# Per-batch conditional MLP with residual and layer normalisation, split-precision matmuls

A Trainium2 kernel in raw Bass, and a series of changes to it. Each change is traced through the code, then its result is given.

For each of 16 batches the kernel reads a condition and runs one of three MLPs (`NR`, `TSR`, `SR`) or none, adds the input and normalises each row. Every operand of the MLP matmuls is split into a high and a low `fp32r` part, and three products are summed in PSUM; the low weights `w_lo` are written over the raw weights `w_raw` in the same SBUF bytes. TensorE multiplies, Activation applies Gelu and scales rows, Vector makes low parts and row statistics, Pool splits most weights, adds biases and computes `rstd`, and the sync queue issues most of the loads and stores. Ordering between engines is by hand-placed semaphores: `take` waits for a count and subtracts it, while plain `wait_ge` leaves the count standing. Batch 0 and the last batch have their own code on some engines, with most of the batches between in `Fori` loops.

## The reference

~~~python
import numpy as np
import jax
import jax.numpy as jnp
def _softmax(x, axis=-1):
    return jax.nn.softmax(x, axis=axis)
def _gelu(x):
    return jax.nn.gelu(x, approximate=True)
def _silu(x):
    return jax.nn.silu(x)
def _sigmoid(x):
    return jax.nn.sigmoid(x)
def _layernorm(x, axis=-1, eps=1e-05):
    m = jnp.mean(x, axis=axis, keepdims=True)
    v = jnp.var(x, axis=axis, keepdims=True)
    return (x - m) / jnp.sqrt(v + eps)
def _scatter_add(tgt, idx, src, axis=0):
    return tgt.at[idx].add(src)
def _segment_sum(src, seg, n):
    return jax.ops.segment_sum(src, seg, n)
kernel_name = 'mk_cond_seq_d1_seqx_r2_a484a7'
def setup_inputs(seed: int=0):
    np.random.seed(seed)
    _w = jnp.asarray
    def _rec_inputs():
        import jax
        import jax.numpy as jnp
        _rk = jax.random.key(seed)
        x = -7.109e-05 + 0.9999 * jax.random.normal(jax.random.fold_in(_rk, 1), (16, 512, 512), jnp.float32)
        _lenS = 512 - jax.random.randint(jax.random.fold_in(_rk, 7), (16,), 0, max(1, 512 // 4) + 1, jnp.int32)
        _lenS2 = 512 - jax.random.randint(jax.random.fold_in(_rk, 8), (16,), 0, max(1, 512 // 4) + 1, jnp.int32)
        itok_B_0_2 = jax.random.randint(jax.random.fold_in(_rk, 11), (16,), 0, 3, jnp.int32)
        return (x, itok_B_0_2)
    x, itok_B_0_2 = _rec_inputs()
    def _L0_cond_setup():
        import jax, jax.numpy as jnp
        import numpy as np
        H = 512
        EPS = 1e-05
        def _gelu(x):
            return jax.nn.gelu(x, approximate=False)
        key = jax.random.key(seed)
        ks = jax.random.split(key, 16)
        s = 1.0 / np.sqrt(H)
        inp = {'x': jax.random.normal(ks[0], (64, 512, H), dtype=jnp.float32), 'condition': jax.random.randint(ks[1], (64,), 0, 3), 'w1_nr': jax.random.normal(ks[2], (H, H), dtype=jnp.float32) * s, 'b1_nr': jnp.zeros((H,), dtype=jnp.float32), 'w2_nr': jax.random.normal(ks[3], (H, H), dtype=jnp.float32) * s, 'b2_nr': jnp.zeros((H,), dtype=jnp.float32), 'w1_tsr': jax.random.normal(ks[4], (H, H), dtype=jnp.float32) * s, 'b1_tsr': jnp.zeros((H,), dtype=jnp.float32), 'w2_tsr': jax.random.normal(ks[5], (H, H), dtype=jnp.float32) * s, 'b2_tsr': jnp.zeros((H,), dtype=jnp.float32), 'w1_sr': jax.random.normal(ks[6], (H, 2 * H), dtype=jnp.float32) * s, 'b1_sr': jnp.zeros((2 * H,), dtype=jnp.float32), 'w2_sr': jax.random.normal(ks[7], (2 * H, H), dtype=jnp.float32) * (1.0 / np.sqrt(2 * H)), 'b2_sr': jnp.zeros((H,), dtype=jnp.float32), 'w3_sr': jax.random.normal(ks[8], (H, H), dtype=jnp.float32) * s, 'b3_sr': jnp.zeros((H,), dtype=jnp.float32), 'gamma': jnp.ones((H,), dtype=jnp.float32), 'beta': jnp.zeros((H,), dtype=jnp.float32)}
        return inp
    _L0_cond_all = _L0_cond_setup()
    _L0_cond_in = {k: v for k, v in _L0_cond_all.items() if k in ('w1_nr', 'b1_nr', 'w2_nr', 'b2_nr', 'w1_tsr', 'b1_tsr', 'w2_tsr', 'b2_tsr', 'w1_sr', 'b1_sr', 'w2_sr', 'b2_sr', 'w3_sr', 'b3_sr', 'gamma', 'beta')}
    del _L0_cond_all
    return {'x': x, 'itok_B_0_2': itok_B_0_2, 'L0_cond_w1_nr': _L0_cond_in['w1_nr'], 'L0_cond_b1_nr': _L0_cond_in['b1_nr'], 'L0_cond_w2_nr': _L0_cond_in['w2_nr'], 'L0_cond_b2_nr': _L0_cond_in['b2_nr'], 'L0_cond_w1_tsr': _L0_cond_in['w1_tsr'], 'L0_cond_b1_tsr': _L0_cond_in['b1_tsr'], 'L0_cond_w2_tsr': _L0_cond_in['w2_tsr'], 'L0_cond_b2_tsr': _L0_cond_in['b2_tsr'], 'L0_cond_w1_sr': _L0_cond_in['w1_sr'], 'L0_cond_b1_sr': _L0_cond_in['b1_sr'], 'L0_cond_w2_sr': _L0_cond_in['w2_sr'], 'L0_cond_b2_sr': _L0_cond_in['b2_sr'], 'L0_cond_w3_sr': _L0_cond_in['w3_sr'], 'L0_cond_b3_sr': _L0_cond_in['b3_sr'], 'L0_cond_gamma': _L0_cond_in['gamma'], 'L0_cond_beta': _L0_cond_in['beta']}
def reference(x, itok_B_0_2, L0_cond_w1_nr, L0_cond_b1_nr, L0_cond_w2_nr, L0_cond_b2_nr, L0_cond_w1_tsr, L0_cond_b1_tsr, L0_cond_w2_tsr, L0_cond_b2_tsr, L0_cond_w1_sr, L0_cond_b1_sr, L0_cond_w2_sr, L0_cond_b2_sr, L0_cond_w3_sr, L0_cond_b3_sr, L0_cond_gamma, L0_cond_beta):
    import jax
    import jax.numpy as jnp
    def _L0_cond_ref(x, condition, w1_nr, b1_nr, w2_nr, b2_nr, w1_tsr, b1_tsr, w2_tsr, b2_tsr, w1_sr, b1_sr, w2_sr, b2_sr, w3_sr, b3_sr, gamma, beta):
        import jax, jax.numpy as jnp
        import numpy as np
        H = 512
        EPS = 1e-05
        def _gelu(x):
            return jax.nn.gelu(x, approximate=False)
        out_nr = _gelu(jnp.einsum('bth,hk->btk', x, w1_nr) + b1_nr)
        out_nr = jnp.einsum('bth,hk->btk', out_nr, w2_nr) + b2_nr
        out_tsr = _gelu(jnp.einsum('bth,hk->btk', x, w1_tsr) + b1_tsr)
        out_tsr = jnp.einsum('bth,hk->btk', out_tsr, w2_tsr) + b2_tsr
        h = _gelu(jnp.einsum('bth,hk->btk', x, w1_sr) + b1_sr)
        h = _gelu(jnp.einsum('bth,hk->btk', h, w2_sr) + b2_sr)
        out_sr = jnp.einsum('bth,hk->btk', h, w3_sr) + b3_sr
        c = condition[:, None, None]
        out = jnp.where(c == 0, out_nr, jnp.where(c == 1, out_tsr, jnp.where(c == 2, out_sr, jnp.zeros_like(x))))
        y = x + out
        mu = jnp.mean(y, axis=-1, keepdims=True)
        var = jnp.mean((y - mu) ** 2, axis=-1, keepdims=True)
        return (y - mu) * jax.lax.rsqrt(var + EPS) * gamma + beta
    x = _L0_cond_ref(x, itok_B_0_2, L0_cond_w1_nr, L0_cond_b1_nr, L0_cond_w2_nr, L0_cond_b2_nr, L0_cond_w1_tsr, L0_cond_b1_tsr, L0_cond_w2_tsr, L0_cond_b2_tsr, L0_cond_w1_sr, L0_cond_b1_sr, L0_cond_w2_sr, L0_cond_b2_sr, L0_cond_w3_sr, L0_cond_b3_sr, L0_cond_gamma, L0_cond_beta)
    return x
_drawn_inputs = setup_inputs
def setup_inputs(seed=0):
    import zlib
    import numpy as np
    out = dict(_drawn_inputs(seed))
    spreads = {'L0_cond_b1_nr': (0.0, 0.1),
     'L0_cond_b2_nr': (0.0, 0.1),
     'L0_cond_b1_tsr': (0.0, 0.332),
     'L0_cond_b2_tsr': (0.0, 0.1),
     'L0_cond_b1_sr': (0.0, 0.319),
     'L0_cond_b2_sr': (0.0, 0.1),
     'L0_cond_b3_sr': (0.0, 0.1),
     'L0_cond_gamma': (1.0, 0.2),
     'L0_cond_beta': (0.0, 0.1)}
    factors = {}
    for name, (base, spread) in spreads.items():
        noise = np.random.default_rng([zlib.crc32(name.encode()), seed]).standard_normal(out[name].shape)
        drawn = base * np.exp(spread * noise) if base else spread * noise
        out[name] = jnp.asarray(drawn.astype(out[name].dtype))
    for name, factor in factors.items():
        out[name] = (out[name] * factor).astype(out[name].dtype)
    return out
~~~

## The kernel

This version passes the check below.

~~~python
from contextlib import ExitStack
import concourse.bass as bass
from concourse import mybir
P = 128
NBATCH = 16
T = 512
H = 512
HC = H // P
TT = T // P
EPS = 1e-5
NR, TSR, SR, NONE = 0, 1, 2, 3
W1, W2, W3 = {NR: 0, SR: 8, TSR: 28}, {NR: 4, SR: 16, TSR: 32}, {SR: 24}
N_WCHUNK = 36
PAIRS = {"nr": (0, 4), "sr1": (4, 4), "sr2": (8, 4), "sr3": (12, 2), "tsr": (14, 4)}
B1, B2 = {NR: 0, TSR: 4, SR: 8}, {SR: 16}
N_BCOL = 20
R_GAMMA, R_BETA, N_ROW = 3, 4, 5
POOL_FIRST = [("sr1", 0), ("sr1", 1)]
POOL_SR = [("sr2", 0), ("sr1", 2), ("sr1", 3), ("sr2", 1), ("sr2", 2), ("sr2", 3), ("sr3", 0), ("sr3", 1)]
POOL_TSR = [("tsr", n) for n in range(4)]
POOL_ALL = POOL_SR + POOL_TSR
ORDER = ([(0, 0), (0, 1), (1, 0), (1, 1), (2, 0), (3, 0), (2, 1), (3, 1)] +
         [(j, t) for t in (2, 3) for j in range(4)])
ORDER_SR = [(j, t) for j in range(2) for t in range(TT)] + [(j, t) for t in range(TT) for j in (2, 3)]
FINISHED_BY_OTHERS_END = TT - 1
N_WARM, N_WARM_SHORT = 9, 3
def conditional_mlp(nc, x, x_t, cond, weights, bias_cols, rows, out):
    fp32, fp32r, i32 = mybir.dt.float32, mybir.dt.float32r, mybir.dt.int32
    ALU, ACT = mybir.AluOpType, mybir.ActivationFunctionType
    ctx = ExitStack()
    with ctx:
        def sb(name, shape, dt=fp32):
            return ctx.enter_context(nc.sbuf_tensor(name, shape, dt))
        def sem(name):
            return ctx.enter_context(nc.semaphore(name))
        w_place = (nc.sbuf_base + 31) // 32 * 32
        sb("w_slab", [P, N_WCHUNK, H])
        w_raw = nc.alloc_sbuf_tensor_at("w_raw", [P, N_WCHUNK, H], fp32, offset=w_place)
        w_lo = nc.alloc_sbuf_tensor_at("w_lo", [P, N_WCHUNK, H], fp32r, offset=w_place)
        w_hi = sb("w_hi", [P, N_WCHUNK, H], fp32r)
        stage = sb("stage", [P, 2, 2, T])
        x_hi = sb("x_hi", [P, HC, T], fp32r)
        x_lo = sb("x_lo", [P, HC, T], fp32r)
        g_hi = sb("g_hi", [P, 4, T], fp32r)
        g_lo = sb("g_lo", [P, 4, T], fp32r)
        y = sb("y", [P, TT, H])
        row = sb("row", [P, N_ROW, H])
        bcol = sb("bcol", [P, N_BCOL])
        cond_sb = sb("cond_sb", [1, NBATCH + 1], i32)
        bn = sb("bn", [P, TT, 6])
        mv = sb("mv", [P, TT, 2])
        var_eps = sb("var_eps", [P, TT])
        rstd = sb("rstd", [P, TT])
        power = sb("power", [P, TT])
        unused = sb("unused", [1, 1])
        bank = [ctx.enter_context(nc.psum_tensor(f"bank{i}", [P, 512], fp32)) for i in range(8)]
        g_hi32 = g_hi[:, :, :].bitcast(fp32)
        ones = nc.const_aps.tensor(1.0, [P, 512], mybir.dt.bfloat16)
        x_hi32 = x_hi[:, :, :].bitcast(fp32)
        w_hi32 = w_hi[:, :, :].bitcast(fp32)
        s_cond, s_pad = sem("s_cond"), sem("s_pad")
        s_const = sem("s_const")
        s_rows = sem("s_rows")
        s_power = sem("s_power")
        s_x_piece = [sem(f"s_x_piece{c}") for c in range(2)]
        s_w_piece = [sem(f"s_w_piece{c}") for c in range(2)]
        s_loaded = {(g, n): sem(f"s_loaded_{g}_{n}") for g, (_, count) in PAIRS.items()
                    for n in range(1 if g == "nr" else 0, count)}
        s_full = [sem(f"s_full{f}") for f in range(2)]
        s_stage = [sem(f"s_stage{f}") for f in range(2)]
        s_hi = sem("s_hi")
        s_first, s_first_w, s_nr = sem("s_first"), sem("s_first_w"), sem("s_nr")
        s_split = {g: sem(f"s_split_{g}") for g in ("sr1", "sr2", "sr3", "tsr")}
        s_x01, s_x23 = sem("s_x01"), sem("s_x23")
        s_h, s_g, s_gs = sem("s_h"), sem("s_g"), sem("s_gs")
        s_y, s_acc = sem("s_y"), sem("s_acc")
        s_row = [sem(f"s_x_row{t}") for t in range(TT)]
        s_xb, s_ev, s_bn, s_mv = sem("s_xb"), sem("s_ev"), sem("s_bn"), sem("s_mv")
        s_moments, s_eps, s_var = sem("s_moments"), sem("s_eps"), sem("s_var")
        s_own = sem("s_own")
        s_rstd, s_rstd_end = sem("s_rstd"), sem("s_rstd_end")
        s_v, s_v_end = sem("s_v"), sem("s_v_end")
        s_n = sem("s_n")
        s_fin, s_fin_end = sem("s_fin"), [sem(f"s_fin_end{h}") for h in range(2)]
        s_out = [sem(f"s_out{t}") for t in range(TT)]
        def take(eng, s, n=1):
            eng.wait_ge(s, n)
            eng.sem_inc(s, -n)
        def dispatch(eng, c, body):
            with eng.If_cmp(c, NR, "IS_EQ"):
                body(NR)
            with eng.Else():
                with eng.If_cmp(c, SR, "IS_EQ"):
                    body(SR)
                with eng.Else():
                    with eng.If_cmp(c, TSR, "IS_EQ"):
                        body(TSR)
                    with eng.Else():
                        body(NONE)
        def first_condition(eng):
            eng.wait_ge(s_cond, 16)
            eng.wait_ge(s_pad, 1)
            c = eng.alloc_register(f"condition_{eng.engine.name}")
            eng.reg_load(c, cond_sb[0:1, 0:1])
            return c
        def batch(eng, c, b, step):
            def read_next():
                nxt = cond_sb[0:1, b + 1:b + 2] if isinstance(b, int) else cond_sb[0:1, bass.ds(b + 1, 1)]
                eng.reg_load(c, nxt)
            dispatch(eng, c, lambda kind: step(kind, read_next))
        def n_hidden(kind):
            return {NR: 4, TSR: 4, SR: 8, NONE: 0}[kind]
        def hidden_bank(kind, j):
            if kind != SR:
                return j
            return (3, 2)[j] if j < 2 else 4 + (j - 2) % 4
        def pair(item):
            group, n = item
            first = 2 * (PAIRS[group][0] + n)
            return slice(first, first + 2)
        halves = [slice(0, H // 2), slice(H // 2, H)]
        out_end = [out.rearrange("b (p c) h -> b p c h", c=TT)[NBATCH - 1, :, TT - 1, h] for h in halves]
        y_end = [y[:, TT - 1, h] for h in halves]
        block = ctx.enter_context(nc.Block())
        @block.sync
        def _(eng):
            x_rows = x.rearrange("b (p c) h -> b p c h", c=TT)
            out_rows = out.rearrange("b (p c) h -> b p c h", c=TT)
            x_halves = x_t.rearrange("b f p n -> (b f) p n")
            def load_pair(item):
                group, n = item
                eng.dma_start(w_raw[:, pair(item), :], weights[PAIRS[group][0] + n].rearrange("p (c n) -> p c n", c=2)
                              ).then_inc(s_loaded[item], 16)
            def tile_of(dram, b, t):
                return dram[bass.ds(b, 1), :, t, :].rearrange("a p h -> p (a h)")
            def store(b, t):
                take(eng, s_fin)
                eng.dma_start(tile_of(out_rows, b, t), y[:, t, :]).then_inc(s_out[t], 16)
            def load_row(b, t):
                eng.dma_start(y[:, t, :], tile_of(x_rows, b, t)).then_inc(s_row[t], 16)
            def load_x(half, f):
                eng.dma_start(stage[:, f, :, :], half.rearrange("p (c n) -> p c n", c=2)).then_inc(s_full[f], 16)
            for c in range(2):
                n = slice(c * T, c * T + T)
                eng.dma_start(stage[:, 0, c, :], x_halves[0][:, n]).then_inc(s_x_piece[c], 16)
                eng.dma_start(w_raw[:, c, :], weights[0][:, n]).then_inc(s_w_piece[c], 16)
            load_x(x_halves[1], 1)
            load_pair(("nr", 1))
            eng.dma_start(bcol[:, :], bias_cols).then_inc(s_const, 16)
            for item in [("nr", 2), ("nr", 3)] + POOL_FIRST:
                load_pair(item)
            eng.dma_start(row[:, :, :].rearrange("p r h -> p (r h)"), rows.rearrange("r h -> (r h)").partition_broadcast(P)
                          ).then_inc(s_rows, 16)
            for f in range(2):
                take(eng, s_stage[f])
                load_x(x_halves[2 + f], f)
            for t in range(TT):
                load_row(0, t)
            landed = POOL_FIRST + POOL_ALL
            for item in POOL_ALL:
                eng.wait_ge(s_loaded[landed[landed.index(item) - 2]], 16)
                load_pair(item)
            def step(b, last=False):
                if not last:
                    for f in range(2):
                        take(eng, s_stage[f])
                        load_x(x_halves[bass.ds(b * 2 + (2 + f), 1), :, :].rearrange("a p n -> p (a n)"), f)
                def reload(t):
                    take(eng, s_out[t], 16)
                    load_row(b, t)
                for t in range(TT):
                    store(b - 1, t)
                    if t >= 2:
                        reload(t - 2)
                reload(2)
                reload(3)
            with eng.Fori(1, NBATCH - 1) as b:
                step(b)
            step(NBATCH - 1, True)
            for t in range(TT - 1):
                store(NBATCH - 1, t)
            take(eng, s_fin_end[0])
            eng.dma_start(out_end[0], y_end[0]).then_inc(s_out[TT - 1], 16)
            for t in range(TT):
                take(eng, s_out[t], 32 if t == TT - 1 else 16)
        @block.tensor
        def _(eng):
            def product(dst, a_hi, a_lo, b_hi, b_lo, first, final):
                eng.matmul(dst, a_hi, b_hi, start=first, stop=False)
                eng.matmul(dst, a_hi, b_lo, start=False, stop=False)
                return eng.matmul(dst, a_lo, b_hi, start=False, stop=final)
            def layer1(kind, j):
                dst, n = bank[hidden_bank(kind, j)][:, :], bass.ts(j % HC, P)
                for c in range(HC):
                    w = W1[kind] + HC * (j // HC) + c
                    if kind == SR and j == 0 and c % 2 == 0:
                        eng.wait_ge(s_split["sr1"], 1 + c // 2)
                    sums = product(dst, w_hi[:, w, n], w_lo[:, w, n], x_hi[:, c, :], x_lo[:, c, :], c == 0, c == HC - 1)
                sums.then_inc(s_h, 1)
            def layer2_sr(j, i):
                w, n = W2[SR] + j, bass.ts(i, P)
                return product(bank[i][:, :], w_hi[:, w, n], w_lo[:, w, n], g_hi[:, j % 4, :], g_lo[:, j % 4, :], j == 0, j == 7)
            def last_layer(w, order, claim):
                seen = 0
                for j, t in order:
                    if j == seen:
                        take(eng, s_gs)
                        seen += 1
                    if claim and j == 0:
                        take(eng, s_acc)
                    n = bass.ts(t, P)
                    sums = product(bank[4 + t][:, :], g_hi[:, j, n], g_lo[:, j, n], w_hi[:, w + j, :], w_lo[:, w + j, :],
                                   j == 0, j == HC - 1)
                    if j == HC - 1:
                        sums.then_inc(s_y, 1)
            def x_taken(f):
                eng.sem_inc(s_stage[f], 1)
            def part(j, c, which):
                dst, n, w = bank[j][:, :], bass.ts(j, P), W1[NR] + c
                a, b = (w_lo if which == 2 else w_hi), (x_lo if which == 1 else x_hi)
                return eng.matmul(dst, a[:, w, n], b[:, c, :], start=c == 0 and which == 0, stop=c == HC - 1 and which == 2)
            def step(kind, read_next):
                if kind == NR:
                    take(eng, s_x01, 1)
                    for c in range(2):
                        eng.wait_ge(s_first, c + 1)
                        eng.wait_ge(s_first_w, c + 1)
                        for which in range(3):
                            if which == 1:
                                if c == 0:
                                    eng.wait_ge(s_nr, 1)
                                else:
                                    take(eng, s_x01, 1)
                                    x_taken(0)
                            if which == 2:
                                eng.wait_ge(s_nr, 2 + c)
                            for j in range(HC):
                                part(j, c, which)
                        if c == 0:
                            read_next()
                    take(eng, s_x23, 1)
                    for c in (2, 3):
                        if c == 3:
                            take(eng, s_x23, 1)
                            x_taken(1)
                        eng.wait_ge(s_first, 3 + c)
                        if c == 2:
                            eng.wait_ge(s_nr, 4)
                        for j in range(2):
                            part(j, c, 0)
                            part(j, c, 1)
                        eng.wait_ge(s_nr, 3 + c)
                        for j in range(2):
                            sums = part(j, c, 2)
                            if c == 3:
                                sums.then_inc(s_h, 1)
                    for j in (2, 3):
                        for c in (2, 3):
                            for which in range(3):
                                sums = part(j, c, which)
                        sums.then_inc(s_h, 1)
                    eng.wait_ge(s_nr, 8)
                    last_layer(W2[kind], ORDER, claim=True)
                    return
                take(eng, s_x01, 2)
                x_taken(0)
                take(eng, s_x23, 2)
                x_taken(1)
                if kind == NONE:
                    read_next()
                    return
                if kind == TSR:
                    eng.wait_ge(s_split["tsr"], 4)
                    for j in range(HC):
                        layer1(kind, j)
                        if j == 0:
                            read_next()
                    last_layer(W2[kind], ORDER, claim=True)
                    return
                for j in range(4):
                    if j >= 2:
                        take(eng, s_acc)
                    layer1(kind, j)
                    if j == 0:
                        read_next()
                for first in (0, 2, 4):
                    eng.wait_ge(s_split["sr2"], first // 2 + 1)
                    for j in (first, first + 1):
                        if j != 1:
                            take(eng, s_gs)
                        for i in range(HC):
                            if j == 0 and i == 2:
                                take(eng, s_gs)
                            layer2_sr(j, i)
                    if first < 4:
                        for j in (first + 4, first + 5):
                            if j < 6:
                                take(eng, s_acc)
                            eng.wait_ge(s_split["sr1"], 4)
                            layer1(kind, j)
                eng.wait_ge(s_split["sr2"], 4)
                take(eng, s_gs, 2)
                for i in range(HC):
                    layer2_sr(6, i)
                    layer2_sr(7, i).then_inc(s_h, 1)
                eng.wait_ge(s_split["sr3"], 2)
                last_layer(W3[SR], ORDER_SR, claim=False)
            for _ in range(N_WARM):
                eng.matmul(bank[7][:, :], ones[:, 0:P], ones, start=True, stop=True)
            for _ in range(N_WARM_SHORT):
                eng.matmul(bank[7][:, 0:P], ones[:, 0:P], ones[:, 0:P], start=True, stop=True)
            eng.sem_inc(s_acc, 4)
            eng.sem_inc(s_x01, 1)
            eng.sem_inc(s_x23, 1)
            cond_of = first_condition(eng)
            def kinds(b):
                def read_next():
                    eng.reg_load(cond_of, cond_sb[0:1, bass.ds(b + 1, 1)])
                def body(kind):
                    with nc.body(f"tensor_kind_{kind}", valid_engines=[eng.engine]):
                        ahead = eng.mark_branch_hint_location()
                        step(kind, read_next)
                        eng.br("tensor_kinds_end").branch_hint(ahead)
                def test(kind, otherwise):
                    eng.br_cmp(cond_of, kind, on_true=f"tensor_kind_{kind}", on_false=otherwise, comp_op="IS_EQ")
                test(NR, "tensor_not_nr")
                body(NR)
                with nc.body("tensor_not_nr", valid_engines=[eng.engine]):
                    test(SR, "tensor_not_sr")
                body(SR)
                with nc.body("tensor_not_sr", valid_engines=[eng.engine]):
                    test(TSR, f"tensor_kind_{NONE}")
                body(TSR)
                body(NONE)
                nc.switch_bb("tensor_kinds_end")
            with eng.Fori(0, NBATCH) as b:
                kinds(b)
        @block.scalar
        def _(eng):
            def gelu(psum, slot, col, landed=1):
                if landed:
                    take(eng, s_h, landed)
                b = bcol[:, col:col + 1]
                eng.activation(g_hi[:, slot, :], psum, ACT.Gelu, bias=b)
                eng.activation(psum, psum, ACT.Gelu, bias=b).then_inc(s_g, 1)
            def split_x(f):
                take(eng, s_full[f], 16)
                eng.copy(x_hi[:, 2 * f:2 * f + 2, :], stage[:, f, :, :]).then_inc(s_hi, 1)
            def body(kind, read_next, last):
                for j in range(n_hidden(kind)):
                    gelu(bank[hidden_bank(kind, j)][:, :], j % 4, B1[kind] + j)
                read_next()
                if kind == SR:
                    for i in range(HC):
                        gelu(bank[i][:, :], i, B2[SR] + i, (1, 1, 2, 0)[i])
                if not last:
                    split_x(0)
                    split_x(1)
                for t in range(FINISHED_BY_OTHERS_END if last else TT):
                    take(eng, s_v)
                    if kind != NONE:
                        eng.sem_inc(s_acc, 1)
                    take(eng, s_rstd)
                    eng.activation(y[:, t, :], y[:, t, :], ACT.Copy, scale=rstd[:, t:t + 1]).then_inc(s_n, 1)
            eng.dma_start(cond_sb[:, 0:NBATCH], cond.rearrange("(a b) -> a b", a=1)).then_inc(s_cond, 16)
            eng.wait_ge(s_power, 1)
            eng.activation(unused[0:1, :], power[0:1, 0:1], ACT.Gelu)
            def hi(dst, src, landed):
                eng.wait_ge(landed, 16)
                eng.copy(dst, src).then_inc(s_first, 1)
            for c in range(2):
                hi(x_hi[:, c, :], stage[:, 0, c, :], s_x_piece[c])
            for c in (2, 3):
                hi(x_hi[:, c, :], stage[:, 1, c - 2, :], s_full[1])
            eng.sem_inc(s_full[1], -16)
            for c in (2, 3):
                hi(w_hi[:, c, :], w_raw[:, c, :], s_loaded["nr", 1])
            for n in (2, 3):
                hi(w_hi[:, pair(("nr", n)), :], w_raw[:, pair(("nr", n)), :], s_loaded["nr", n])
            eng.wait_ge(s_const, 16)
            cond_of = first_condition(eng)
            with eng.Fori(0, NBATCH - 1) as b:
                batch(eng, cond_of, b, lambda kind, read_next: body(kind, read_next, False))
            batch(eng, cond_of, NBATCH - 1, lambda kind, read_next: body(kind, read_next, True))
            take(eng, s_fin_end[1])
            eng.dma_start(out_end[1], y_end[1]).then_inc(s_out[TT - 1], 16)
        @block.vector
        def _(eng):
            def lo_chunk(psum, slot):
                take(eng, s_g)
                eng.tensor_tensor(g_lo[:, slot, :], psum, g_hi32[:, slot, :], ALU.subtract).then_inc(s_gs, 1)
            def split_x(f, done, n):
                c = slice(2 * f, 2 * f + 2)
                take(eng, s_hi)
                eng.tensor_tensor(x_lo[:, c, :], stage[:, f, :, :], x_hi32[:, c, :], ALU.subtract).then_inc(done, n)
            def made_in(kind, t):
                return y[:, t, :] if kind == NONE else bank[4 + t][:, :]
            def residual(kind, t):
                take(eng, s_xb)
                if kind != NONE:
                    take(eng, s_y)
                    eng.tensor_tensor(bank[4 + t][:, :], bank[4 + t][:, :], y[:, t, :], ALU.add).then_inc(s_ev, 1)
            def stats(kind, t):
                if kind != NONE:
                    take(eng, s_ev)
                eng.bn_stats(bn[:, t, :], made_in(kind, t)).then_inc(s_bn, 1)
            def moments(kind, t):
                take(eng, s_bn)
                eng.bn_aggr(mv[:, t, :], bn[:, t, :]).then_inc(s_mv, 1)
            def centre(kind, t, done=s_v):
                eng.scalar_tensor_tensor(out=y[:, t, :], in0=made_in(kind, t), scalar=mv[:, t, 0:1], in1=row[:, R_GAMMA, :],
                                         op0=ALU.subtract, op1=ALU.mult).then_inc(done, 1)
            def variance(t, n=1):
                take(eng, s_mv, n)
                eng.tensor_scalar(var_eps[:, t:t + n], mv[:, t:t + n, 1], EPS, None, ALU.add).then_inc(s_var, n)
            def finish(t):
                take(eng, s_v_end)
                take(eng, s_rstd_end)
                for h in range(2):
                    eng.scalar_tensor_tensor(out=y_end[h], in0=y_end[h], scalar=rstd[:, t:t + 1], in1=row[:, R_BETA, halves[h]],
                                             op0=ALU.mult, op1=ALU.add).then_inc(s_fin_end[h], 1)
            def hidden(kind):
                for j in range(n_hidden(kind)):
                    lo_chunk(bank[hidden_bank(kind, j)][:, :], j % 4)
                if kind == SR:
                    for i in range(HC):
                        lo_chunk(bank[i][:, :], i)
            def body(kind, read_next):
                read_next()
                hidden(kind)
                split_x(0, s_x01, 2)
                split_x(1, s_x23, 2)
                eng.wait_ge(s_rows, 16)
                for t in range(0, TT, 2):
                    residual(kind, t)
                    residual(kind, t + 1)
                    stats(kind, t)
                    stats(kind, t + 1)
                    moments(kind, t)
                    moments(kind, t + 1)
                    if t == 0:
                        take(eng, s_mv, 2)
                        eng.sem_inc(s_moments, 2)
                    else:
                        variance(t, 2)
                    centre(kind, t)
                    centre(kind, t + 1)
            def body_end(kind, read_next):
                hidden(kind)
                residual(kind, 0)
                stats(kind, 0)
                residual(kind, 1)
                moments(kind, 0)
                stats(kind, 1)
                variance(0)
                centre(kind, 0)
                moments(kind, 1)
                residual(kind, 2)
                variance(1)
                centre(kind, 1)
                stats(kind, 2)
                moments(kind, 2)
                variance(2)
                centre(kind, 2)
                residual(kind, 3)
                stats(kind, 3)
                moments(kind, 3)
                variance(3)
                centre(kind, 3, s_v_end)
                finish(TT - 1)
            eng.memset(cond_sb[0:1, NBATCH:NBATCH + 1], 0).then_inc(s_pad, 1)
            def lo(dst, raw, hi32, n_first, done):
                if n_first:
                    eng.wait_ge(s_first, n_first)
                eng.tensor_tensor(dst, raw, hi32, ALU.subtract).then_inc(done, 1)
            def x_low(c, n_first, done):
                lo(x_lo[:, c, :], stage[:, c // 2, c % 2, :], x_hi32[:, c, :], n_first, done)
            def w_low(c, n_first):
                lo(w_lo[:, c, :], w_raw[:, c, :], w_hi32[:, c, :], n_first, s_nr)
            for c in range(2):
                eng.wait_ge(s_w_piece[c], 16)
                eng.tensor_copy(w_hi[:, c, :], w_raw[:, c, :]).then_inc(s_first_w, 1)
                x_low(c, c + 1, (s_nr, s_x01)[c])
                eng.wait_ge(s_first_w, c + 1)
                w_low(c, 0)
            x_low(2, 3, s_nr)
            x_low(3, 4, s_x23)
            w_low(2, 5)
            w_low(3, 6)
            for n in (2, 3):
                w_low(pair(("nr", n)), 5 + n)
            cond_of = first_condition(eng)
            with eng.Fori(0, NBATCH - 1) as b:
                batch(eng, cond_of, b, body)
            batch(eng, cond_of, NBATCH - 1, body_end)
        @block.gpsimd
        def _(eng):
            def split_hi(item):
                c = pair(item)
                eng.wait_ge(s_loaded[item], 16)
                eng.tensor_scalar(w_hi[:, c, :], w_raw[:, c, :], 1.0, 0.0, ALU.mult, ALU.add).then_inc(s_own, 1)
            def split_lo(item):
                c = pair(item)
                take(eng, s_own)
                eng.tensor_tensor(w_lo[:, c, :], w_raw[:, c, :], w_hi32[:, c, :], ALU.subtract).then_inc(s_split[item[0]], 1)
            def split(item):
                split_hi(item)
                split_lo(item)
            def split_lo_chunk(item, c):
                if c == 0:
                    take(eng, s_own)
                n = pair(item).start + c
                lo = eng.tensor_tensor(w_lo[:, n, :], w_raw[:, n, :], w_hi32[:, n, :], ALU.subtract)
                if c == 1:
                    lo.then_inc(s_split[item[0]], 1)
            def add_bias(kind, tiles=range(TT)):
                for t in tiles:
                    take(eng, s_row[t], 16)
                    if kind == NONE:
                        eng.sem_inc(s_xb, 1)
                    else:
                        eng.tensor_tensor(y[:, t, :], y[:, t, :], row[:, kind, :], ALU.add).then_inc(s_xb, 1)
            def deviations(t, n):
                if t == 0:
                    take(eng, s_moments, n)
                    eng.tensor_scalar(var_eps[:, t:t + n], mv[:, t:t + n, 1], EPS, None, ALU.add).then_inc(s_eps, n)
                    take(eng, s_eps, n)
                else:
                    take(eng, s_var, n)
                eng.tensor_tensor(rstd[:, t:t + n], var_eps[:, t:t + n], power[:, t:t + n], ALU.pow).then_inc(s_rstd, n)
            def deviation_end(t, done=s_rstd):
                take(eng, s_var)
                eng.tensor_tensor(rstd[:, t:t + 1], var_eps[:, t:t + 1], power[:, t:t + 1], ALU.pow).then_inc(done, 1)
            def shift(t):
                take(eng, s_n)
                eng.tensor_tensor(y[:, t, :], y[:, t, :], row[:, R_BETA, :], ALU.add).then_inc(s_fin, 1)
            def deviations_of_all():
                for t in (0, 2):
                    deviations(t, 2)
            def shift_all():
                for t in range(TT):
                    shift(t)
            def bias(kind, read_next):
                read_next()
                add_bias(kind)
            def bias_end(kind, read_next):
                add_bias(kind)
            eng.memset(power[:, :], -0.5).then_inc(s_power, 1)
            eng.wait_ge(s_power, 1)
            split(POOL_FIRST[0])
            split_hi(POOL_FIRST[1])
            split_lo_chunk(POOL_FIRST[1], 0)
            eng.wait_ge(s_rows, 16)
            cond_of = first_condition(eng)
            cond_of_0 = eng.alloc_register("first_condition_Pool")
            eng.reg_load(cond_of_0, cond_sb[0:1, 0:1])
            def first(kind, read_next):
                read_next()
                if kind == SR:
                    split_lo_chunk(POOL_FIRST[1], 1)
                    add_bias(kind)
                else:
                    add_bias(kind, (0, 1))
                    split_lo_chunk(POOL_FIRST[1], 1)
                    add_bias(kind, (2, 3))
                if kind == NR:
                    deviations(0, 2)
                    split_hi(POOL_SR[0])
                    deviations(2, 2)
                    split_lo(POOL_SR[0])
                    for item in POOL_SR[1:6]:
                        split(item)
                    shift_all()
                    for item in POOL_SR[6:]:
                        split(item)
                elif kind == SR:
                    for item in POOL_SR:
                        split(item)
                    deviations_of_all()
                    shift_all()
                elif kind == TSR:
                    for item in POOL_TSR:
                        split(item)
                    deviations_of_all()
                    shift_all()
                    for item in POOL_SR:
                        split(item)
                else:
                    deviations_of_all()
                    shift_all()
                    for item in POOL_SR:
                        split(item)
            batch(eng, cond_of, 0, first)
            def split_tsr(items):
                with eng.If_cmp(cond_of_0, TSR, "IS_NE"):
                    for item in items:
                        split(item)
            def second(kind, read_next):
                bias(kind, read_next)
                ahead = len(POOL_TSR) if kind == TSR else 3
                split_tsr(POOL_TSR[:ahead])
                deviations_of_all()
                shift_all()
                if ahead < len(POOL_TSR):
                    split_tsr(POOL_TSR[ahead:])
            batch(eng, cond_of, 1, second)
            batch(eng, cond_of, 2, bias)
            with eng.Fori(3, NBATCH - 1) as b:
                deviations_of_all()
                shift_all()
                batch(eng, cond_of, b, bias)
            deviations_of_all()
            shift_all()
            batch(eng, cond_of, NBATCH - 1, bias_end)
            deviation_end(0)
            deviation_end(1)
            shift(0)
            deviation_end(2)
            shift(1)
            shift(2)
            deviation_end(3, s_rstd_end)
def kernel(x, itok_B_0_2, L0_cond_w1_nr, L0_cond_b1_nr, L0_cond_w2_nr, L0_cond_b2_nr, L0_cond_w1_tsr, L0_cond_b1_tsr,
           L0_cond_w2_tsr, L0_cond_b2_tsr, L0_cond_w1_sr, L0_cond_b1_sr, L0_cond_w2_sr, L0_cond_b2_sr, L0_cond_w3_sr,
           L0_cond_b3_sr, L0_cond_gamma, L0_cond_beta):
    import numpy as np
    import concourse.bacc as bacc
    from concourse.bass_utils import run_bass_kernel_spmd
    x = np.ascontiguousarray(x)
    def by_column(w):
        h, n = w.shape
        return np.asarray(w).reshape(P, HC, n // H, H).transpose(1, 2, 0, 3).reshape(-1, P, H)
    def by_half(w):
        h, n = w.shape
        return np.asarray(w).reshape(P, HC, n // H, H).transpose(2, 1, 0, 3).reshape(-1, P, H)
    def by_chunk(w):
        return np.asarray(w).reshape(-1, P, H)
    chunks = np.concatenate([
        by_column(L0_cond_w1_nr), by_chunk(L0_cond_w2_nr), by_half(L0_cond_w1_sr), by_chunk(L0_cond_w2_sr),
        by_chunk(L0_cond_w3_sr), by_column(L0_cond_w1_tsr), by_chunk(L0_cond_w2_tsr)])
    arrays = {
        "x": x,
        "x_t": np.ascontiguousarray(
            x.reshape(NBATCH, P, TT, P, HC).transpose(0, 4, 3, 2, 1).reshape(NBATCH, 2, 2, P, T).transpose(0, 1, 3, 2, 4)
        ).reshape(NBATCH, 2, P, 2 * T),
        "cond": np.ascontiguousarray(itok_B_0_2),
        "weights": np.ascontiguousarray(chunks.reshape(N_WCHUNK // 2, 2, P, H).transpose(0, 2, 1, 3)).reshape(-1, P, 2 * H),
        "bias_cols": np.ascontiguousarray(np.concatenate([
            np.asarray(L0_cond_b1_nr), np.asarray(L0_cond_b1_tsr), np.asarray(L0_cond_b1_sr), np.asarray(L0_cond_b2_sr)]).reshape(N_BCOL, P).T),
        "rows": np.stack([np.asarray(a) for a in (L0_cond_b2_nr, L0_cond_b2_tsr, L0_cond_b3_sr, L0_cond_gamma, L0_cond_beta)]),
    }
    nc = bacc.Bacc("TRN2", target_bir_lowering=False, num_devices=1)
    args = [nc.dram_tensor(n, a.shape, mybir.dt.from_np(a.dtype), kind="ExternalInput").ap() for n, a in arrays.items()]
    out = nc.dram_tensor("out", x.shape, mybir.dt.float32, kind="ExternalOutput").ap()
    conditional_mlp(nc, *args, out)
    result = run_bass_kernel_spmd(nc, [arrays], core_ids=[0])
    return result.results[0]["out"]
~~~

## The check

Each version is built for the chip and then run in the instruction-level simulator with its race detector on. The run must end, and the outputs must be finite and agree with the reference within bounds. A version can fail by a data race (a PSUM bank conflict among them), a semaphore race, a deadlock, NaN or inf, wrong values, a read of memory that it has not written, or a refusal by the build. The simulator fills memory that was never written with NaN and refuses most reads of bytes that still belong to an earlier tile.

## Change 1, to the kernel above

~~~diff
--- before.py
+++ after.py
@@ -23,7 +23,7 @@
          [(j, t) for t in (2, 3) for j in range(4)])
 ORDER_SR = [(j, t) for j in range(2) for t in range(TT)] + [(j, t) for t in range(TT) for j in (2, 3)]
 FINISHED_BY_OTHERS_END = TT - 1
-N_WARM, N_WARM_SHORT = 9, 3
+N_WARM, N_WARM_SHORT = 9, 4
 def conditional_mlp(nc, x, x_t, cond, weights, bias_cols, rows, out):
     fp32, fp32r, i32 = mybir.dt.float32, mybir.dt.float32r, mybir.dt.int32
     ALU, ACT = mybir.AluOpType, mybir.ActivationFunctionType
@@ -53,6 +53,7 @@
         rstd = sb("rstd", [P, TT])
         power = sb("power", [P, TT])
         unused = sb("unused", [1, 1])
+        total, minus_mean, squares, eps = sb("total", [P, 1]), sb("minus_mean", [P, 1]), sb("squares", [P, 1]), sb("eps", [P, 1])
         bank = [ctx.enter_context(nc.psum_tensor(f"bank{i}", [P, 512], fp32)) for i in range(8)]
         g_hi32 = g_hi[:, :, :].bitcast(fp32)
         ones = nc.const_aps.tensor(1.0, [P, 512], mybir.dt.bfloat16)
@@ -79,6 +80,7 @@
         s_moments, s_eps, s_var = sem("s_moments"), sem("s_eps"), sem("s_var")
         s_own = sem("s_own")
         s_rstd, s_rstd_end = sem("s_rstd"), sem("s_rstd_end")
+        s_made, s_total, s_mean, s_squares, s_stats0 = sem("s_made"), sem("s_total"), sem("s_mean"), sem("s_squares"), sem("s_stats0")
         s_v, s_v_end = sem("s_v"), sem("s_v_end")
         s_n = sem("s_n")
         s_fin, s_fin_end = sem("s_fin"), [sem(f"s_fin_end{h}") for h in range(2)]
@@ -346,6 +348,18 @@
             def split_x(f):
                 take(eng, s_full[f], 16)
                 eng.copy(x_hi[:, 2 * f:2 * f + 2, :], stage[:, f, :, :]).then_inc(s_hi, 1)
+            def first_tile_statistics(kind):
+                made = y[:, 0, :] if kind == NONE else bank[4][:, :]
+                take(eng, s_made)
+                eng.activation(bank[0][:, :], made, ACT.Copy, accum_out=total[:, :]).then_inc(s_total, 1)
+                take(eng, s_total)
+                eng.activation(minus_mean[:, :], total[:, :], ACT.Copy, scale=-1.0 / H).then_inc(s_mean, 1)
+                eng.activation(mv[:, 0, 0:1], total[:, :], ACT.Copy, scale=1.0 / H)
+                take(eng, s_mean)
+                eng.activation(bank[0][:, :], made, ACT.Square, bias=minus_mean[:, :], accum_out=squares[:, :]).then_inc(s_squares, 1)
+                take(eng, s_squares)
+                eng.sem_inc(s_stats0, 1)
+                eng.activation(var_eps[:, 0:1], squares[:, :], ACT.Identity, scale=1.0 / H, bias=eps[:, :]).then_inc(s_var, 1)
             def body(kind, read_next, last):
                 for j in range(n_hidden(kind)):
                     gelu(bank[hidden_bank(kind, j)][:, :], j % 4, B1[kind] + j)
@@ -353,7 +367,9 @@
                 if kind == SR:
                     for i in range(HC):
                         gelu(bank[i][:, :], i, B2[SR] + i, (1, 1, 2, 0)[i])
-                if not last:
+                if last:
+                    first_tile_statistics(kind)
+                else:
                     split_x(0)
                     split_x(1)
                 for t in range(FINISHED_BY_OTHERS_END if last else TT):
@@ -395,11 +411,13 @@
                 eng.tensor_tensor(x_lo[:, c, :], stage[:, f, :, :], x_hi32[:, c, :], ALU.subtract).then_inc(done, n)
             def made_in(kind, t):
                 return y[:, t, :] if kind == NONE else bank[4 + t][:, :]
-            def residual(kind, t):
+            def residual(kind, t, done=s_ev):
                 take(eng, s_xb)
                 if kind != NONE:
                     take(eng, s_y)
-                    eng.tensor_tensor(bank[4 + t][:, :], bank[4 + t][:, :], y[:, t, :], ALU.add).then_inc(s_ev, 1)
+                    eng.tensor_tensor(bank[4 + t][:, :], bank[4 + t][:, :], y[:, t, :], ALU.add).then_inc(done, 1)
+                elif done is s_made:
+                    eng.sem_inc(s_made, 1)
             def stats(kind, t):
                 if kind != NONE:
                     take(eng, s_ev)
@@ -447,17 +465,15 @@
                     centre(kind, t + 1)
             def body_end(kind, read_next):
                 hidden(kind)
-                residual(kind, 0)
-                stats(kind, 0)
+                residual(kind, 0, s_made)
                 residual(kind, 1)
-                moments(kind, 0)
                 stats(kind, 1)
-                variance(0)
+                moments(kind, 1)
+                take(eng, s_stats0)
                 centre(kind, 0)
-                moments(kind, 1)
-                residual(kind, 2)
                 variance(1)
                 centre(kind, 1)
+                residual(kind, 2)
                 stats(kind, 2)
                 moments(kind, 2)
                 variance(2)
@@ -545,6 +561,7 @@
                 add_bias(kind)
             def bias_end(kind, read_next):
                 add_bias(kind)
+            eng.memset(eps[:, :], EPS)
             eng.memset(power[:, :], -0.5).then_inc(s_power, 1)
             eng.wait_ge(s_power, 1)
             split(POOL_FIRST[0])
~~~

The change moves the last batch's first-tile statistics to the Scalar engine, which accumulates sums and writes `mv[:, 0, 0:1]` and `var_eps[:, 0:1]`. Two things are to be checked: whether each `s_var` count that `deviation_end` takes stands for the `var_eps` column it then reads, with two engines incrementing, and whether `mv[:, 0, 0:1]` has been written before `centre(kind, 0)` reads it.

In the last batch `s_var` is raised four times: once by Activation's write of `var_eps[:, 0:1]`, and once each by Vector's `variance(1)`, `variance(2)` and `variance(3)`. Pool takes four, and its first take, in `deviation_end(0)`, guards a read of column 0. Activation runs `eng.sem_inc(s_stats0, 1)` before it issues that `var_eps` write. Vector's `take(eng, s_stats0)` therefore covers the Square but not the write, and `centre(kind, 0)` and `variance(1)` follow at once.

Nothing orders Vector's increment after Activation's, or after Pool's first wait. Either can carry `s_var` from 0 to 1. The totals agree, four against four, but a count does not name its producer, so `deviation_end(0)` can pass on column 1's count while column 0 still holds the previous batch's value.

`mv[:, 0, 0:1]` is written by an Activation Copy ahead of the Square. The Trainium skill's PSUM page calls that queue strict FIFO; the Square's completion raises `s_squares`, Activation takes it and raises `s_stats0`, and Vector takes that before `centre(kind, 0)`. That place holds; `s_var` is a semaphore race.

Verdict: it fails with a semaphore race.

Result: the version failed with a semaphore race.

~~~text
SemaphoreRace: DVE (I-1900) increments semaphore 155:s_var from 0 to 1 and is not ordered after Pool (I-2854)'s wait for it >= 1, which can be met by Activation (I-1276) (incremented it to 1) and also by this update: on hardware the wait may pass after either.
~~~

## Change 2, to the kernel above

~~~diff
--- before.py
+++ after.py
@@ -556,13 +556,7 @@
             eng.reg_load(cond_of_0, cond_sb[0:1, 0:1])
             def first(kind, read_next):
                 read_next()
-                if kind == SR:
-                    split_lo_chunk(POOL_FIRST[1], 1)
-                    add_bias(kind)
-                else:
-                    add_bias(kind, (0, 1))
-                    split_lo_chunk(POOL_FIRST[1], 1)
-                    add_bias(kind, (2, 3))
+                add_bias(kind)
                 if kind == NR:
                     deviations(0, 2)
                     split_hi(POOL_SR[0])
@@ -591,21 +585,11 @@
                     for item in POOL_SR:
                         split(item)
             batch(eng, cond_of, 0, first)
-            def split_tsr(items):
-                with eng.If_cmp(cond_of_0, TSR, "IS_NE"):
-                    for item in items:
-                        split(item)
-            def second(kind, read_next):
-                bias(kind, read_next)
-                ahead = len(POOL_TSR) if kind == TSR else 3
-                split_tsr(POOL_TSR[:ahead])
-                deviations_of_all()
-                shift_all()
-                if ahead < len(POOL_TSR):
-                    split_tsr(POOL_TSR[ahead:])
-            batch(eng, cond_of, 1, second)
-            batch(eng, cond_of, 2, bias)
-            with eng.Fori(3, NBATCH - 1) as b:
+            batch(eng, cond_of, 1, bias)
+            with eng.If_cmp(cond_of_0, TSR, "IS_NE"):
+                for item in POOL_TSR:
+                    split(item)
+            with eng.Fori(2, NBATCH - 1) as b:
                 deviations_of_all()
                 shift_all()
                 batch(eng, cond_of, b, bias)
~~~

The change reduces `first` to one `add_bias(kind)` before its splits, and places all of `second`'s `POOL_TSR` splits after batch 1's `bias`, with the loop starting at 2. Two things are to be checked: whether every `w_lo` chunk of `POOL_FIRST` is still produced and `s_split["sr1"]` reaches 4, and whether each batch still gets its `deviations_of_all` and `shift_all` once, in order.

`("sr1", 1)` is pair 5, so `pair` gives chunks 10 and 11. The prologue still runs `split_hi(POOL_FIRST[1])` on both, then `split_lo_chunk(POOL_FIRST[1], 0)`, which subtracts chunk 10 only and raises nothing. The call with `c == 1`, which wrote `w_lo` chunk 11 and raised `s_split["sr1"]`, is gone from `first`. The remaining increments come from `("sr1", 0)`, `("sr1", 2)` and `("sr1", 3)`: three, not four.

In an `SR` batch `layer1(kind, 0)` waits for `1 + c // 2`. At `c == 2` that is 2, which the increment from `("sr1", 2)` meets. At `c == 3` it reads `w_lo[:, 11, n]`, since `W1[SR]` is 8. Those bytes were written only as `w_raw`, at the same offset, so the read is of a `w_lo` chunk never produced; a chip would multiply by raw weights. The later `eng.wait_ge(s_split["sr1"], 4)` could never be met either, but `layer1(kind, 0)` precedes it.

The statistics keep their order: batch 0 in `first`, batches 1 to 13 in the loop's 13 trips from 2 to 14, batch 14 after it. That place holds.

Verdict: it reads memory that it has not written, or goes out of bounds.

Result: the version read memory that it had not written, or went out of bounds.

~~~text
RuntimeError: Attempt to read data for sbuf tensor w_lo_50 (id: 8) accessed memory that's potentially conflicting with
  - w_raw_49 (line 38, 
~~~

## Change 3, to the kernel above

~~~diff
--- before.py
+++ after.py
@@ -23,7 +23,7 @@
          [(j, t) for t in (2, 3) for j in range(4)])
 ORDER_SR = [(j, t) for j in range(2) for t in range(TT)] + [(j, t) for t in range(TT) for j in (2, 3)]
 FINISHED_BY_OTHERS_END = TT - 1
-N_WARM, N_WARM_SHORT = 9, 3
+N_WARM, N_WARM_SHORT = 9, 4
 def conditional_mlp(nc, x, x_t, cond, weights, bias_cols, rows, out):
     fp32, fp32r, i32 = mybir.dt.float32, mybir.dt.float32r, mybir.dt.int32
     ALU, ACT = mybir.AluOpType, mybir.ActivationFunctionType
@@ -53,6 +53,7 @@
         rstd = sb("rstd", [P, TT])
         power = sb("power", [P, TT])
         unused = sb("unused", [1, 1])
+        total, minus_mean, squares, eps = sb("total", [P, 1]), sb("minus_mean", [P, 1]), sb("squares", [P, 1]), sb("eps", [P, 1])
         bank = [ctx.enter_context(nc.psum_tensor(f"bank{i}", [P, 512], fp32)) for i in range(8)]
         g_hi32 = g_hi[:, :, :].bitcast(fp32)
         ones = nc.const_aps.tensor(1.0, [P, 512], mybir.dt.bfloat16)
@@ -79,6 +80,8 @@
         s_moments, s_eps, s_var = sem("s_moments"), sem("s_eps"), sem("s_var")
         s_own = sem("s_own")
         s_rstd, s_rstd_end = sem("s_rstd"), sem("s_rstd_end")
+        s_made, s_total, s_mean, s_squares, s_stats0, s_var0 = [
+            sem(n) for n in ("s_made", "s_total", "s_mean", "s_squares", "s_stats0", "s_var0")]
         s_v, s_v_end = sem("s_v"), sem("s_v_end")
         s_n = sem("s_n")
         s_fin, s_fin_end = sem("s_fin"), [sem(f"s_fin_end{h}") for h in range(2)]
@@ -346,6 +349,18 @@
             def split_x(f):
                 take(eng, s_full[f], 16)
                 eng.copy(x_hi[:, 2 * f:2 * f + 2, :], stage[:, f, :, :]).then_inc(s_hi, 1)
+            def first_tile_statistics(kind):
+                made = y[:, 0, :] if kind == NONE else bank[4][:, :]
+                take(eng, s_made)
+                eng.activation(bank[0][:, :], made, ACT.Copy, accum_out=total[:, :]).then_inc(s_total, 1)
+                take(eng, s_total)
+                eng.activation(minus_mean[:, :], total[:, :], ACT.Copy, scale=-1.0 / H).then_inc(s_mean, 1)
+                eng.activation(mv[:, 0, 0:1], total[:, :], ACT.Copy, scale=1.0 / H)
+                take(eng, s_mean)
+                eng.activation(bank[0][:, :], made, ACT.Square, bias=minus_mean[:, :], accum_out=squares[:, :]).then_inc(s_squares, 1)
+                take(eng, s_squares)
+                eng.sem_inc(s_stats0, 1)
+                eng.activation(var_eps[:, 0:1], squares[:, :], ACT.Identity, scale=1.0 / H, bias=eps[:, :]).then_inc(s_var0, 1)
             def body(kind, read_next, last):
                 for j in range(n_hidden(kind)):
                     gelu(bank[hidden_bank(kind, j)][:, :], j % 4, B1[kind] + j)
@@ -353,7 +368,9 @@
                 if kind == SR:
                     for i in range(HC):
                         gelu(bank[i][:, :], i, B2[SR] + i, (1, 1, 2, 0)[i])
-                if not last:
+                if last:
+                    first_tile_statistics(kind)
+                else:
                     split_x(0)
                     split_x(1)
                 for t in range(FINISHED_BY_OTHERS_END if last else TT):
@@ -395,11 +412,13 @@
                 eng.tensor_tensor(x_lo[:, c, :], stage[:, f, :, :], x_hi32[:, c, :], ALU.subtract).then_inc(done, n)
             def made_in(kind, t):
                 return y[:, t, :] if kind == NONE else bank[4 + t][:, :]
-            def residual(kind, t):
+            def residual(kind, t, done=s_ev):
                 take(eng, s_xb)
                 if kind != NONE:
                     take(eng, s_y)
-                    eng.tensor_tensor(bank[4 + t][:, :], bank[4 + t][:, :], y[:, t, :], ALU.add).then_inc(s_ev, 1)
+                    eng.tensor_tensor(bank[4 + t][:, :], bank[4 + t][:, :], y[:, t, :], ALU.add).then_inc(done, 1)
+                elif done is s_made:
+                    eng.sem_inc(s_made, 1)
             def stats(kind, t):
                 if kind != NONE:
                     take(eng, s_ev)
@@ -447,17 +466,15 @@
                     centre(kind, t + 1)
             def body_end(kind, read_next):
                 hidden(kind)
-                residual(kind, 0)
-                stats(kind, 0)
+                residual(kind, 0, s_made)
                 residual(kind, 1)
-                moments(kind, 0)
                 stats(kind, 1)
-                variance(0)
+                moments(kind, 1)
+                take(eng, s_stats0)
                 centre(kind, 0)
-                moments(kind, 1)
-                residual(kind, 2)
                 variance(1)
                 centre(kind, 1)
+                residual(kind, 2)
                 stats(kind, 2)
                 moments(kind, 2)
                 variance(2)
@@ -528,8 +545,8 @@
                 else:
                     take(eng, s_var, n)
                 eng.tensor_tensor(rstd[:, t:t + n], var_eps[:, t:t + n], power[:, t:t + n], ALU.pow).then_inc(s_rstd, n)
-            def deviation_end(t, done=s_rstd):
-                take(eng, s_var)
+            def deviation_end(t, done=s_rstd, ready=s_var):
+                take(eng, ready)
                 eng.tensor_tensor(rstd[:, t:t + 1], var_eps[:, t:t + 1], power[:, t:t + 1], ALU.pow).then_inc(done, 1)
             def shift(t):
                 take(eng, s_n)
@@ -545,6 +562,7 @@
                 add_bias(kind)
             def bias_end(kind, read_next):
                 add_bias(kind)
+            eng.memset(eps[:, :], EPS)
             eng.memset(power[:, :], -0.5).then_inc(s_power, 1)
             eng.wait_ge(s_power, 1)
             split(POOL_FIRST[0])
~~~

The change moves the last batch's first-tile statistics to the Scalar engine, adds `s_var0` for its `var_eps` column, and gives `deviation_end` a `ready` parameter. Two things are to be checked: whether `eps` and `mv[:, 0, 0:1]` are written before their readers on other engines, and whether the semaphore each `deviation_end` call takes is the one its `var_eps` column's writer increments.

`eng.memset(eps[:, :], EPS)` stands ahead of the `power` memset on Pool. The Trainium skill's GPSIMD page says a core starts an instruction once it finishes its share of the one before, and completion needs all eight cores. So `s_power`, which Activation waits for at its start, covers `eps`. The Copy into `mv[:, 0, 0:1]` precedes the Square in Activation's FIFO queue; `s_squares` and then `s_stats0` lead to Vector's `centre(kind, 0)`. Both writes are ordered.

The write of `var_eps[:, 0:1]` ends in `.then_inc(s_var0, 1)`. `deviation_end` has `ready=s_var` as its default, and the tail still calls `deviation_end(0)` with no `ready` argument, so nothing takes `s_var0`. The first take of `s_var` is met by `variance(1)`. Vector reached that through `s_stats0`, which Activation raised before issuing the `var_eps` write. Pool's `pow` on column 0 thus has no order against that write: a data race.

The counts are short too: `variance(1)` to `variance(3)` give three, four calls take four, and `deviation_end(3)` would wait for ever. The read of column 0 comes earlier.

Verdict: it fails with a data race.

Result: the version failed with a data race.

~~~text
RaceCondition: Single-core race (core 0)
READ(var_eps) without proper synchronization with prior op WRITE(var_eps) which is Activation instruction #329, but this READ is only synchronized with Activation instructions through #328.
Prior Instruction I-1276 : ACT Activation out=[dt.float32@var_eps_set:[[4, 128], [1, 1]]] in=[dt.float32@squares_set:[[1, 128], [1, 1]], dt.float32@eps_set:[[1, 128], [1, 1]], 0.001953125, 0] func=ActivationFunctionType.Identity  update:S[s_var0]++1
Current Instruction I-2855 :  PL TensorTensor out=[dt.float32@rstd_set:[[4, 128], [1, 1]]] in=[dt.float32@var_eps_set:[[4, 128], [1, 1]], dt.float32@power_set:[[4, 128], [1, 1]]] op=AluOpType.pow  update:S[s_rstd]++1
~~~

## Change 4, to the kernel above

~~~diff
--- before.py
+++ after.py
@@ -521,12 +521,9 @@
                     else:
                         eng.tensor_tensor(y[:, t, :], y[:, t, :], row[:, kind, :], ALU.add).then_inc(s_xb, 1)
             def deviations(t, n):
-                if t == 0:
-                    take(eng, s_moments, n)
-                    eng.tensor_scalar(var_eps[:, t:t + n], mv[:, t:t + n, 1], EPS, None, ALU.add).then_inc(s_eps, n)
-                    take(eng, s_eps, n)
-                else:
-                    take(eng, s_var, n)
+                take(eng, s_moments, n)
+                eng.tensor_scalar(var_eps[:, t:t + n], mv[:, t:t + n, 1], EPS, None, ALU.add).then_inc(s_var, n)
+                take(eng, s_var, n)
                 eng.tensor_tensor(rstd[:, t:t + n], var_eps[:, t:t + n], power[:, t:t + n], ALU.pow).then_inc(s_rstd, n)
             def deviation_end(t, done=s_rstd):
                 take(eng, s_var)
@@ -547,9 +544,8 @@
                 add_bias(kind)
             eng.memset(power[:, :], -0.5).then_inc(s_power, 1)
             eng.wait_ge(s_power, 1)
-            split(POOL_FIRST[0])
-            split_hi(POOL_FIRST[1])
-            split_lo_chunk(POOL_FIRST[1], 0)
+            for item in POOL_FIRST:
+                split(item)
             eng.wait_ge(s_rows, 16)
             cond_of = first_condition(eng)
             cond_of_0 = eng.alloc_register("first_condition_Pool")
~~~

The change makes `deviations` compute `var_eps` on Pool for both tile pairs, using `s_moments` and `s_var`, and splits both `POOL_FIRST` items fully in the prologue. Two things are to be checked: whether `s_moments` and `s_var` increments on Vector and Pool match what `deviations` takes for each pair, and whether each `POOL_FIRST` chunk of `w_lo`, which shares memory with `w_raw`, is subtracted exactly once.

Vector's `body` raises `s_moments` by 2 only at `t == 0`; at `t == 2` it runs `variance(t, 2)`, which adds 2 to `s_var`. The new `deviations` takes 2 of `s_moments` for each pair, 4 per batch against 2 raised. The second call would starve: the next 2 need Vector's next batch, whose `residual` needs `s_xb` from the Pool queue that is waiting. `s_var` would also be raised by both engines. These faults lie in `deviations`, which `first` calls only after its bias adds.

The prologue now runs `split` on both items of `POOL_FIRST`. For `("sr1", 1)` that subtracts chunks 10 and 11 and writes `w_lo` over the bytes of `w_raw`. `first` still calls `split_lo_chunk(POOL_FIRST[1], 1)` on every path, before any `deviations`. It computes `n` as 11 and reads `w_raw[:, n, :]`, bytes that now belong to `w_lo`.

That second subtraction is met first, and it reads memory whose raw contents are gone. A chip would store the low part minus `w_hi`, and `s_split["sr1"]` would be due five increments, not four.

Verdict: it reads memory that it has not written, or goes out of bounds.

Result: the version read memory that it had not written, or went out of bounds.

~~~text
RuntimeError: Attempt to read data for sbuf tensor w_raw_49 (id: 7) accessed memory that's potentially conflicting with
  - w_lo_50 (line 39, 
~~~

## Change 5, to the kernel above

~~~diff
--- before.py
+++ after.py
@@ -547,22 +547,15 @@
                 add_bias(kind)
             eng.memset(power[:, :], -0.5).then_inc(s_power, 1)
             eng.wait_ge(s_power, 1)
-            split(POOL_FIRST[0])
-            split_hi(POOL_FIRST[1])
-            split_lo_chunk(POOL_FIRST[1], 0)
+            for item in POOL_FIRST:
+                split(item)
             eng.wait_ge(s_rows, 16)
             cond_of = first_condition(eng)
             cond_of_0 = eng.alloc_register("first_condition_Pool")
             eng.reg_load(cond_of_0, cond_sb[0:1, 0:1])
             def first(kind, read_next):
                 read_next()
-                if kind == SR:
-                    split_lo_chunk(POOL_FIRST[1], 1)
-                    add_bias(kind)
-                else:
-                    add_bias(kind, (0, 1))
-                    split_lo_chunk(POOL_FIRST[1], 1)
-                    add_bias(kind, (2, 3))
+                add_bias(kind)
                 if kind == NR:
                     deviations(0, 2)
                     split_hi(POOL_SR[0])
@@ -591,21 +584,11 @@
                     for item in POOL_SR:
                         split(item)
             batch(eng, cond_of, 0, first)
-            def split_tsr(items):
-                with eng.If_cmp(cond_of_0, TSR, "IS_NE"):
-                    for item in items:
-                        split(item)
-            def second(kind, read_next):
-                bias(kind, read_next)
-                ahead = len(POOL_TSR) if kind == TSR else 3
-                split_tsr(POOL_TSR[:ahead])
-                deviations_of_all()
-                shift_all()
-                if ahead < len(POOL_TSR):
-                    split_tsr(POOL_TSR[ahead:])
-            batch(eng, cond_of, 1, second)
-            batch(eng, cond_of, 2, bias)
-            with eng.Fori(3, NBATCH - 1) as b:
+            batch(eng, cond_of, 1, bias)
+            with eng.If_cmp(cond_of_0, TSR, "IS_NE"):
+                for item in POOL_TSR:
+                    split(item)
+            with eng.Fori(2, NBATCH - 1) as b:
                 deviations_of_all()
                 shift_all()
                 batch(eng, cond_of, b, bias)
~~~

The change splits both `POOL_FIRST` items fully in the prologue, reduces `first` to one `add_bias(kind)` before its splits, and places all of `second`'s `POOL_TSR` splits after batch 1's `bias`. Two things are to be checked: whether each `POOL_FIRST` chunk is split once and `s_split["sr1"]` reaches 4, and whether the new Pool order leaves no engine waiting in a cycle on `s_split["tsr"]` or `s_rstd`.

`split` runs `split_hi` and `split_lo` on a whole pair: one `s_own` raised and taken, two chunks subtracted, one `s_split` increment. The prologue covers chunks 8 to 11 and gives `s_split["sr1"]` 2. `first` no longer calls `split_lo_chunk`, so no chunk is read as `w_raw` after becoming `w_lo`. Each branch of `first` runs all of `POOL_SR` once, including `("sr1", 2)` and `("sr1", 3)`, which makes 4.

If batch 0 is `TSR`, `first` splits `POOL_TSR` after `add_bias`. The rows it takes are loaded after `s_stage`, which TensorE raises in `x_taken` before `eng.wait_ge(s_split["tsr"], 4)`. Otherwise the splits follow batch 1's `bias`. Its rows need batch 0 stored, which `first` enables through `shift_all`, and the sync queue's `s_stage` takes, which a `TSR` batch 1 again satisfies before its wait. The splits themselves wait only for `s_loaded` and `s_own`.

`deviations_of_all` for batch 1 opens the loop at 2. `first`, 13 trips and the call after the loop serve batches 0 to 14, raising `s_rstd` by 60 in all against Activation's 15 × 4 takes. No circle forms.

Verdict: it passes the check.

Result: the version passed the check.
